# A change to a kernel

A Trainium2 kernel in raw Bass. Each change is traced through the code before it is run; then its result is given, and at the end why.

## The inputs

From the reference program:

~~~python
kernel_name = 'mk_conv_attn_hybrid_d4_conv_nhwc96_r4_de6c17'
~~~

The reference program's inputs, by name, type and shape:

~~~text
x: float32 [32, 56, 56, 24]
L0_conv_ln1_g: float32 [24]
L0_conv_ln1_b: float32 [24]
L0_conv_wq: float32 [24, 24]
L0_conv_wk: float32 [24, 24]
L0_conv_wv: float32 [24, 24]
L0_conv_wo: float32 [24, 24]
L0_conv_bo: float32 [24]
L0_conv_w1: float32 [24, 96]
L0_conv_b1: float32 [96]
L0_conv_w2: float32 [96, 24]
L0_conv_b2: float32 [24]
L0_conv_ln2_g: float32 [24]
L0_conv_ln2_b: float32 [24]
L1_conv_ln_w: float32 [24]
L1_conv_ln_b: float32 [24]
L1_conv_w_in: float32 [24, 96]
L1_conv_b_in: float32 [96]
L1_conv_conv_w: float32 [3, 3, 48, 24]
L1_conv_conv_b: float32 [24]
L2_attn_w1: float32 [48, 24]
L2_attn_bn1_gamma: float32 [48]
L2_attn_bn1_beta: float32 [48]
L2_attn_bn1_mean: float32 [48]
L2_attn_bn1_var: float32 [48]
L2_attn_r: float32 [48, 48]
L2_attn_i: float32 [48, 48]
L2_attn_rb: float32 [48]
L2_attn_ib: float32 [48]
L2_attn_w2: float32 [24, 48]
L2_attn_bn2_gamma: float32 [24]
L2_attn_bn2_beta: float32 [24]
L2_attn_bn2_mean: float32 [24]
L2_attn_bn2_var: float32 [24]
L2_ffn_W1: float32 [96, 24]
L2_ffn_b1: float32 [96]
L2_ffn_W2: float32 [24, 96]
L2_ffn_b2: float32 [24]
L3_attn_w1: float32 [48, 24]
L3_attn_bn1_gamma: float32 [48]
L3_attn_bn1_beta: float32 [48]
L3_attn_bn1_mean: float32 [48]
L3_attn_bn1_var: float32 [48]
L3_attn_r: float32 [48, 48]
L3_attn_i: float32 [48, 48]
L3_attn_rb: float32 [48]
L3_attn_ib: float32 [48]
L3_attn_w2: float32 [24, 48]
L3_attn_bn2_gamma: float32 [24]
L3_attn_bn2_beta: float32 [24]
L3_attn_bn2_mean: float32 [24]
L3_attn_bn2_var: float32 [24]
L3_ffn_W1: float32 [96, 24]
L3_ffn_b1: float32 [96]
L3_ffn_W2: float32 [24, 96]
L3_ffn_b2: float32 [24]
~~~

## The kernel

This version passes the check below. Parts that the changes do not touch are left out, as marked.

~~~python
import numpy as np
from contextlib import ExitStack
import concourse.bass as bass
from concourse import mybir
from concourse.alu_op_type import AluOpType as ALU
F32 = mybir.dt.float32
F16 = mybir.dt.float16
F8 = mybir.dt.float8e5
ACT = mybir.ActivationFunctionType
AX = mybir.AxisListType
B, HW, C = 32, 56, 24
NTOK = HW * HW
QI = 4
NQ = B // QI
RW = 32
WS, SHIFT, NH, DH = 7, 3, 3, 8
L = WS * WS
NW = HW // WS
TW = NW * L
HID = 96
HC = HID // RW
CI = 48
TR = 8
TT = TR * HW
# ... lines 25 to 30 stand in the diff
VW = DH + 1
PADL = 64
STEPS = NW * NW // 2
SIDE = PADL + L
HEADS_OF = [(0, 1), (2, 0), (1, 2)]
PADW = HW + 2
KEEP = [("center", 128), ("variance", 128), ("hmask", 3), ("wo", 128),
        ("bo", 1), ("b2", 1), ("cb", 1), ("f3", 2 * HW)]
NBN = 2 * (QI * CI + 2 * RW + 1)
RAW = [("d1", 128), ("d2", 128), ("wq", 128), ("wk", 128), ("wv", 3 * QI * 2 * VW), ("w1", HC * 128),
# ... lines 41 to 45 left out
       ("f1", 2 * HW), ("R0", PAIR), ("R1", PAIR), ("E0", 8 * PAIR), ("E1", 8 * PAIR)]
def offsets(table):
    at, out = 0, {}
# ... lines 49 to 65 left out
    at = GROUP_AT[g] + CR[g] * c
# ... lines 67 to 114 left out
def user_before(bank, k):
    same = [j for j in range(0 if k >= 0 else -NW, k) if bank(j) == bank(k)]
    return same[-1] if same else None
MLP_ORDER = [0, NW - 1] + list(range(1, NW - 1))
def rows_needed(i):
    rows = {(h - SHIFT) % HW // WS for h in range(TR * i, TR * i + TR)}
    return max(MLP_ORDER.index(w) for w in rows) + 1
def score_bank(k):
    return 2 if k < AHEAD and k % 2 else 0
def query_bank(u):
    return 6 if u else 5
def key_bank(u):
# ... lines 127 to 148 stand in the diff
    return n - scalar_fills(n)
FILLS = 2 * LAYER_STEPS
SC_FILLS, VE_FILLS = scalar_fills(FILLS), vector_fills(FILLS)
CHUNK = 6
def build_kernel(nc, x, keep, raw, g2, g4, out, nq=NQ):
    ctx = ExitStack()
    with ctx:
        def sb(name, shape, dt=F32):
            return ctx.enter_context(nc.sbuf_tensor(name, shape, dt))
# ... lines 158 to 170 stand in the diff
        sq = sb("sq", [128, 2, TT])
        lv = sb("lv", [128, 2, TT])
        rs = sb("rs", [128, 2, TT])
        wq = sb("wq", [128, 128])
        wk = sb("wk", [128, 128])
        wv = sb("wv", [128, 2, 2 * C])
        ident = sb("ident", [128, 128])
        spread = sb("spread", [128, 128])
        w1 = sb("w1", [128, HID])
        w2 = sb("w2", [HID, RW])
        wconv = sb("wconv", [128, 9, RW])
        mix1 = sb("mix1", [128, 2, QI * CI])
        mix2 = sb("mix2", [YR, 2, 2 * RW])
        ffn1 = sb("ffn1", [128, 2, HC, 128], F8)
        ffn2 = sb("ffn2", [128, 2, HC, 128], F8)
# ... lines 186 to 194 stand in the diff
        def K(name):
            at, n = KEEP_AT[name]
            return keep_sb[:, at:at + n]
        def R(name):
            at, n = RAW_AT[name]
            return area_h[:, at:at + n]
        xhc = xh[:, :].rearrange("p (w h) -> p w h", h=64)
        def part(area, at, *shape):
            n = int(np.prod(shape))
            v = area[:, at:at + n]
# ... lines 205 to 209 left out
        at = 0
        km, at = part(area_h, at, 2, NW, NH * L)
        qk, at = part(area_h, NTOK, 5, NW, PADL)
# ... lines 213 to 219 stand in the diff
        osb, at = part(area_y, 0, 2, TW)
        osn, at = part(area_y, at, 2, TW)
        lns, at = part(area_y, at, TW)
        rec, at = part(area_y, at, TW)
        assert at <= NTOK
        ring = area_z.rearrange("p (b u n) -> p b u n", b=2, n=NH * PADL)
        def value_blocks(b, jj):
            base = ring[64 * jj:64 * jj + L, b, :, 32 * jj:32 * jj + 1]
            return bass.AP(base.tensor, base.offset,
                           [*base.ap[0:1], [NH * PADL, 2 * NW], [PADL + DH, NH], [1, DH]])
        hid, _ = part(area_y, 0, 4, 2, TW)
        pad = area_t[:, 0:PADW * PADW].rearrange("p (h w) -> p h w", w=PADW)
        yc, at = [None, None], 0
        for g in range(GROUPS):
            yc[g], at = part(area_y, at, QI, CW[g])
# ... lines 235 to 246 stand in the diff
        at += HC * TT
        r16 = area_t[:, at:at + HC * TT // 2].bitcast(F16).rearrange("p (m n) -> p m n", m=HC)
        at += HC * TT // 2
        hq8 = area_t[:, at:at + HC * TT // 2].bitcast(F8).rearrange("p (b m n) -> p b m n", b=2, m=HC)
        at += HC * TT // 2
        o16 = area_t[:, at:at + TT].bitcast(F16).rearrange("p (b n) -> p b n", b=2)
        at += TT
        p16 = area_t[:, at:at + TT // 2].bitcast(F16)
        assert at + TT // 2 <= HW * PAIR
        loaded, tables_loaded = sem("weights_loaded"), sem("transform_tables_loaded")
        x_loaded, w2_loaded = sem("x_loaded"), sem("down_weights_loaded")
        stored = sem("quad_stored")
        su_pe, su_ve, su_sc = sem("setup_product"), sem("setup_vector"), sem("setup_root")
        centered, squared, var_made, logged, root, normed = (
            sem("centered"), sem("squared"), sem("variance_made"), sem("variance_logged"),
            sem("inverse_deviation"), sem("tile_normed"))
        q_made, k_made, v_made = sem("q_made"), sem("k_made"), sem("v_made")
        q_kept, k_kept, v_kept = sem("q_kept"), sem("k_kept"), sem("v_kept")
        q_masked, k_masked = sem("q_masked_by_head"), sem("k_masked_by_head")
        scored, maxed = sem("scores_made"), sem("row_max")
        max_turned, max_kept, max_rows = sem("max_turned"), sem("turned_max_kept"), sem("max_rows_written")
        cross, exped, weighed = sem("turned_scores_made"), sem("probs_ready"), sem("values_weighed")
# ... lines 269 to 275 stand in the diff
            sem("border_zeroed"), sem("conv_made"), sem("conv_negative_exp"), sem("conv_log"),
            sem("conv_sigmoid"), sem("silu_done"), sem("silu_at_its_image"), sem("conv_added"))
        terms_loaded, table_made, table_stored = (
# ... lines 279 to 284 stand in the diff
        f_up, f_half, f_relu, f_hid, f_down, f_out, f_bias, ffn_added = (
            sem("ffn_up"), sem("ffn_up_half"), sem("ffn_relu"), sem("ffn_hidden"), sem("ffn_down"),
            sem("ffn_down_half"), sem("ffn_biased"), sem("ffn_added"))
        passed_pe, passed_ve, passed_gp = sem("pe_passed"), sem("vector_passed"), sem("gpsimd_passed")
# ... lines 289 to 291 left out
        def _(sp):
            sp.dma_start(keep_sb[:, :], keep).then_inc(loaded, 16)
            sp.dma_start(area_h[:, 0:RAW_LOADED], raw[:, 0:RAW_LOADED]).then_inc(loaded, 16)
            sp.sem_inc(stored, 1)
            def load(q):
                sp.dma_start(xw[:, :], x[bass.ds(q, 1), :, :].rearrange("a p n -> (a p) n")
                             ).then_inc(x_loaded, 16)
            def store(q):
                for a, b in ((0, NT - 1), (NT - 1, NT)):
                    sp.wait_ge(ffn_added, q * 2 * NT + NT + b)
                    for j in range(QI):
                        sp.dma_start(out[bass.ds(q, 1), C * j:C * j + C, TT * a:TT * b].rearrange("a p n -> (a p) n"),
                                     xs[RW * j:RW * j + C, TT * a:TT * b]).then_inc(stored, 16)
            load(0)
            at = RAW_AT["m28"][0]
            sp.dma_start(m29[1:128, :], raw[0:127, at:at + QI * CI]).then_inc(m29_loaded, 16)
            sp.dma_start(m29[0:1, :], raw[127:128, at:at + QI * CI]).then_inc(m29_loaded, 16)
            at = RAW_AT["mix2_0"][0]
            for to, n, frm in ((0, CI, 0), (CI, 64 - CI, PAIR), (64, CI, CI)):
                sp.dma_start(down[to:to + n, :, :],
                             raw[frm:frm + n, at:at + 4 * RW].rearrange("p (l n) -> p l n", l=2)
                             ).then_inc(down_loaded, 16)
            for to, n, frm in ((0, HW, 0), (HW + 1, 64 - HW - 1, HW + 1), (64, HW, 0)):
                for u in range(2):
                    a, b = HW * u + frm, HW * u + frm + n
                    at = RAW_AT["f1"][0]
                    sp.dma_start(turns[to:to + n, u, :], raw[a:b, at:at + 2 * HW]).then_inc(terms_loaded, 16)
                    for l in range(2):
                        at = RAW_AT[f"R{l}"][0]
                        sp.dma_start(terms[to:to + n, l, u, :], raw[a:b, at:at + CI]).then_inc(terms_loaded, 16)
            for to in (HW, 64 + HW):
                for u in range(2):
                    sp.dma_start(turns[to:to + 1, u, :], g2[HW + u:HW + u + 1, 0, :]).then_inc(terms_loaded, 16)
                    for l in range(2):
                        at = RAW_AT[f"E{l}"][0] + PAIR * u
                        sp.dma_start(terms[to:to + 1, l, u, :], raw[0:1, at:at + CI]).then_inc(terms_loaded, 16)
            at = RAW_AT["w2"][0]
            for m in range(HC):
                sp.dma_start(w2[RW * m:RW * m + RW, :], raw[0:RW, at + 128 * m:at + 128 * m + RW]
# ... lines 331 to 341 stand in the diff
            def write_max_rows(q):
                for t in range(NW):
                    sp.wait_ge(max_kept, q * NW + t + 1)
                    sp.wait_ge(q_masked, q * NW + t + 1)
                    for j in range(QI):
                        g, jj = j // 2, j % 2
                        sp.dma_start(
                            qm[RW * j + 28:RW * j + 29, t % 3, :, :].rearrange("p w (h n) -> p (w h) n", n=L),
                            mxt[NW * NH * g:NW * NH * g + NW * NH, t % 2, PADL * jj:PADL * jj + L]
                        ).then_inc(max_rows, 16)
            def tables(q, between):
                if q == 0:
                    sp.wait_ge(max_rows, NW * 64)
                    load_transforms()
                sp.wait_ge(attended, q * NW + NW)
                sp.wait_ge(table_stored, 2 * CI // CHUNK * 16)
# ... lines 358 to 364 stand in the diff
                tables(q, lambda: load(q + 1))
                store(q)
            write_max_rows(nq - 1)
            tables(nq - 1, lambda: sp.sem_inc(x_loaded, 16))
            store(nq - 1)
            sp.wait_ge(stored, 1 + 32 * QI * nq)
# ... lines 371 to 378 stand in the diff
                    r = slice(64 * jj, 64 * jj + L)
                    for h, c in ((0, 24), (1, 25), (2, 26), (0, 27)):
                        o = PADL * h + RW * jj + c
# ... lines 382 to 387 stand in the diff
            gp.affine_select(ident[:, :], area_y[:, 0:128], [[-1, 128]], ALU.is_equal, 0.0,
                             base=0, channel_multiplier=1)
            gp.affine_select(spread[:, :].rearrange("p (j h d) -> p j h d", j=QI, h=RW // DH),
                             area_y[:, 0:128].rearrange("p (j h d) -> p j h d", j=QI, h=RW // DH),
                             [[-RW, QI], [-1, RW // DH], [0, DH]], ALU.is_equal, 0.0,
# ... lines 393 to 401 stand in the diff
                if n >= 1:
                    gp.wait_ge(table_stored, 16 * n)
                for u in range(2):
                    gp.tensor_tensor(
                        piece[:, u, :, :], terms[:, l, u, c0:c0 + CHUNK].unsqueeze(2).broadcast_to(whole),
                        turns[:, u, :].unsqueeze(1).broadcast_to(whole), ALU.mult).then_inc(table_made, 1)
                gp.wait_ge(table_made, 3 * n + 2)
                gp.tensor_tensor(piece[:, 0, :, :], piece[:, 0, :, :], piece[:, 1, :, :], ALU.add
                                 ).then_inc(table_made, 1)
                gp.wait_ge(table_made, 3 * n + 3)
                gp.dma_start(f1_all[l, :, 2 * HW * c0:2 * HW * (c0 + CHUNK)].rearrange("p (s n) -> p s n", n=2 * HW),
                             piece[:, 0, :, :]).then_inc(table_stored, 16)
            def input_pads():
# ... lines 415 to 426 stand in the diff
                gp.memset(pad[:, 0:1, :], 0.0)
                gp.memset(pad[:, HW + 1:HW + 2, :], 0.0)
                gp.memset(pad[:, 1:HW + 1, 0:1], 0.0)
# ... lines 430 to 433 left out
                for n_row, i in enumerate(MLP_ORDER):
                    gp.wait_ge(mlp_added, q * NW + n_row + 1)
                    gp.sem_inc(passed_gp, 1)
                    top = WS - SHIFT
                    rows = ((0, WS, WS * i + SHIFT),) if i < NW - 1 else (
# ... lines 439 to 441 left out
                    for a0, a1, h in rows:
                        for w0, we, b0, b1, c in cols:
                            n = (we - w0) * (b1 - b0)
                            ins = gp.tensor_copy(
                                ov[:, h:h + a1 - a0, c:c + n].rearrange("p h (w b) -> p h w b", b=b1 - b0),
# ... lines 447 to 463 stand in the diff
                at = h1[0:121, 0:1, 4 * j:4 * j + 1]
# ... lines 465 to 483 stand in the diff
            act.activation(R("var"), R("var"), ACT.Sqrt).then_inc(su_sc, 1)
            def square(q, which, i):
                k = LN_AT[which, i]
# ... lines 487 to 593 left out
            def mixer(q, l):
                for st in range(ST_FFN):
                    for j in range(ST_STEPS[st]):
                        n = step_of(l, st, j)
                        if on_scalar(n):
                            act.wait_ge(filled, q * FILLS + n + 1)
                            dst, src = mixer_move(st, j, n)
                            act.activation(dst, src, ACT.Relu if st in (ST_H, ST_F2) else ACT.Copy
                                           ).then_inc(sc_kept, 1)
            def ffn(q, l):
                for s in range(FFN_SLOTS):
# ... lines 605 to 617 left out
                    if 0 <= s - 1 < NT:
                        k = l * NT + s - 1
                        for m in range(HC):
# ... lines 621 to 623 left out
                            act.activation(a16[:, (s - 1) % 2, m, :], ps[:, 4 + m, 0:TT], ACT.Copy
# ... lines 625 to 633 left out
            for q in range(nq):
                window_attention(q)
                mlp(q)
                conv(q)
                for l in range(2):
                    mixer(q, l)
# ... lines 640 to 646 stand in the diff
                ve.wait_ge(su_ve, n_su[0])
            ve.wait_ge(loaded, 32)
            su(ve.tensor_scalar(R("var"), R("var"), EPS, None, ALU.add))
            ve.wait_ge(su_sc, 1)
            su(ve.reciprocal(R("var"), R("var")))
            su(ve.tensor_tensor(R("gamma"), R("gamma"), R("var"), ALU.mult))
            su(ve.tensor_tensor(R("mean"), R("mean"), R("gamma"), ALU.mult))
            su(ve.tensor_tensor(R("beta"), R("beta"), R("mean"), ALU.subtract))
            ve.wait_ge(down_loaded, 48)
            for l in range(2):
                a, b = l * QI * CI, (l + 1) * QI * CI
                su(ve.tensor_tensor(R("mean")[:, a:b], R("m28"), R("beta")[:, a:b], ALU.mult))
                su(ve.tensor_tensor(R("var")[:, a:b], R(f"mix1_{l}"), R("gamma")[:, a:b], ALU.mult))
                su(ve.tensor_tensor(mix1[:, l, :], R("var")[:, a:b], R("mean")[:, a:b], ALU.add))
                a = 2 * QI * CI + l * 2 * RW
                su(ve.tensor_tensor(mix2[:, l, :], down[0:YR, l, :],
                                    R("gamma")[0:YR, a:a + 2 * RW], ALU.mult))
# ... lines 664 to 696 left out
            def scale(q, which, i, o, **kw):
# ... lines 698 to 703 left out
                if kw:
                    ve.sem_inc(passed_ve, 1)
                ve.tensor_tensor(o, a, b, ALU.mult, **kw).then_inc(normed, 1)
# ... lines 707 to 713 left out
            def window_attention(q):
                for n in range(-8, STEPS + 5):
                    t, dw = n // 4, n % 4
                    k = n + AHEAD
                    if 0 <= k < STEPS:
# ... lines 719 to 722 left out
                        ve.tensor_reduce(
                            mx[0:SIDE, u % 2, :].rearrange("p (g c r) -> p g c r", g=2, c=4)[:, :, k % 4],
                            ps[0:SIDE, score_bank(k):score_bank(k) + 2, 0:6 * L].rearrange(
                                "p g (r n) -> p g r n", n=L),
                            AX.X, ALU.max).then_inc(maxed, 1)
                    if dw == 0 and 0 <= t - 2 < NW:
                        sl = slice(TW * (t - 2), TW * (t - 1))
                        ve.wait_ge(projected, q * NW + t - 1)
                        ve.scalar_tensor_tensor(xw[:, sl], ps[:, 5, 0:TW], K("bo"), xw[:, sl],
                                                ALU.add, ALU.add).then_inc(attended, 1)
                    if dw == 0 and 0 <= t - 3 < NW:
                        scale_windows(q, LN_WIN2, t - 3)
                    if dw == 1 and t + 2 < NW:
# ... lines 736 to 739 left out
                        ve.tensor_tensor(
                            km[:, u % 2, :, :].rearrange("p w (h n) -> p w h n", n=L),
                            ks[:, u % 3, :, 0:L].unsqueeze(2).broadcast_to([128, NW, NH, L]),
                            K("hmask").unsqueeze(1).unsqueeze(3).broadcast_to([128, NW, NH, L]),
                            ALU.mult).then_inc(k_masked, 1)
                    if dw == 2 and 0 <= t + 1 < NW:
# ... lines 746 to 752 stand in the diff
                            ins = ve.tensor_copy(
                                value_blocks(u % 2, jj),
                                ps[64 * jj:64 * jj + L, 7, 0:NW * 2 * C].rearrange(
                                    "p (u h d) -> p u h d", h=NH, d=DH))
                        ins.then_inc(v_kept, 1)
                    if dw == 3 and t + 2 < NW:
# ... lines 759 to 762 left out
                        ve.tensor_tensor(
                            qm[:, u % 3, :, :].rearrange("p w (h n) -> p w h n", n=L),
                            qs[:, u % 2, :, 0:L].unsqueeze(2).broadcast_to([128, NW, NH, L]),
                            K("hmask").unsqueeze(1).unsqueeze(3).broadcast_to([128, NW, NH, L]),
                            ALU.mult).then_inc(q_masked, 1)
                    if dw == 2 and 0 <= t - 1 < NW:
# ... lines 769 to 771 left out
                        ve.tensor_tensor(osn[:, (t - 1) % 2, :], osb[:, (t - 1) % 2, :], rec, ALU.mult
                                         ).then_inc(out_normed, 1)
            def mlp(q):
                for i in range(NW):
# ... lines 776 to 778 left out
                    ve.scalar_tensor_tensor(xw[:, sl], ps[:, down_bank(i), 0:TW], K("b2"), xw[:, sl],
                                            ALU.add, ALU.add).then_inc(mlp_added, 1)
            def conv(q):
                for i in range(NT):
                    scale_conv(q, i)
                for g in range(GROUPS):
                    for p in range(2):
# ... lines 786 to 788 left out
                        ve.scalar_tensor_tensor(o, ps[:, 4 * g + 2 * p:4 * g + 2 * p + 2, 0:CW[g]], K("cb"), o,
                                                ALU.add, ALU.mult).then_inc(silued, 1)
                    for c in range(CHUNKS):
                        sl = chunk_rows(g, c)
                        ve.wait_ge(conv_moved, (q * GROUPS + g) * CHUNKS + c + 1)
                        ve.tensor_tensor(xs[:, sl], xs[:, sl], ps[:, 4 * g + c, 0:CW[g]], ALU.add
# ... lines 795 to 799 left out
            def mixer(q, l):
                for st in range(ST_FFN):
                    for j in range(ST_STEPS[st]):
# ... lines 803 to 810 stand in the diff
                            ins.then_inc(ve_kept, 1)
            def ffn(q, l):
                o = l * (HC + 1)
                for s in range(FFN_SLOTS):
                    if s < NT:
                        n = step_of(l, ST_FFN, s)
                        ve.wait_ge(filled, q * FILLS + n + 1)
                        sl = slice(TT * s, TT * s + TT)
                        ve.scalar_tensor_tensor(xs[:, sl], ps[:, 7, 0:TT], bn_bias[:, l:l + 1],
                                                xs[:, sl], ALU.add, ALU.add).then_inc(ve_kept, 1)
                    if 0 <= s - 1 < NT:
                        scale(q, LN_FFN(l), s - 1, xq8[:, TT * (s - 1):TT * s], saturate=False)
# ... lines 823 to 826 left out
                    if 0 <= s - 2 < NT:
# ... lines 828 to 831 left out
                        ve.tensor_scalar(p16, o16[:, s % 2, :], fb[:, o + HC:o + HC + 1], None,
                                         ALU.add).then_inc(f_bias, 1)
                        ve.wait_ge(f_bias, q * 2 * NT + k + 1)
                        sl = slice(TT * (s - 2), TT * (s - 1))
                        ve.tensor_tensor(xs[:, sl], xs[:, sl], p16, ALU.add).then_inc(ffn_added, 1)
                    if 0 <= s - 1 < NT:
                        b, k = (s - 1) % 2, l * NT + s - 1
                        for m in range(HC):
# ... lines 840 to 842 left out
                            ve.tensor_scalar(r16[:, m, :], a16[:, b, m, :], fb[:, o + m:o + m + 1],
                                             0.0, ALU.add, ALU.max).then_inc(f_relu, 1)
                        ve.wait_ge(f_relu, (q * 2 * NT + k + 1) * HC)
                        if k >= 2:
                            ve.wait_ge(f_down, q * 2 * NT + k - 1)
                        ve.sem_inc(passed_ve, 1)
# ... lines 849 to 854 stand in the diff
                mlp(q)
                conv(q)
                for l in range(2):
# ... lines 858 to 860 left out
        def _(pe):
            def mm(o, a, b, start=True, stop=True):
                return pe.matmul(o, a, b, start=start, stop=stop)
            pe.wait_ge(loaded, 32)
            mm(ps[:, 0, 0:128], R("d1"), R("wq")).then_inc(su_pe, 1)
            mm(ps[:, 0, 128:256], R("d1"), R("wk")).then_inc(su_pe, 1)
            mm(ps[:, 0, 256:256 + 3 * QI * 2 * VW], R("d1"), R("wv")).then_inc(su_pe, 1)
            mm(ps[:, 1, 0:HC * 128], R("d2"), R("w1")).then_inc(su_pe, 1)
            mm(ps[0:CI, 1, HC * 128:HC * 128 + RW], R("win")[0:RW, :], R("d3")[0:RW, :]).then_inc(su_pe, 1)
            def conv_weights():
                pe.wait_ge(su_ve, N_WIN)
                mm(ps[:, 0, 0:9 * RW], R("d1")[0:CI, :], R("conv")[0:CI, :]).then_inc(su_pe, 1)
            def keep_busy(bank, n):
# ... lines 874 to 892 left out
            def norm(q, which):
# ... lines 894 to 901 left out
                pe.wait_ge(pads_ready, 3)
            def first_keys(q):
                xt = xh[:, 0:TW]
                mm(ps[:, key_bank(0), 0:TW], wk[:, :], xt).then_inc(k_made, 1)
                mm(ps[:, query_bank(0), 0:TW], wq[:, :], xt).then_inc(q_made, 1)
            def window_attention(q):
                def quadrants(bank, still, moving, w, dst):
                    for j in range(QI):
                        g, jj = j // 2, j % 2
                        r = slice(RW * j, RW * j + RW)
                        ins = mm(ps[PADL * jj:PADL * jj + PADL, bank + g, dst:dst + NH * L],
# ... lines 913 to 919 stand in the diff
                    t, dw = n // 4, n % 4
                    k = n + AHEAD
                    if 0 <= k < STEPS:
# ... lines 923 to 930 left out
                        pe.sem_inc(passed_pe, 1)
                        for i in range(2):
                            ins = quadrants(score_bank(k), qs[:, u % 2], km[:, u % 2], 2 * (k % 4) + i, NH * L * i)
                        ins.then_inc(scored, 1)
                    if 0 <= n < STEPS:
# ... lines 936 to 941 left out
                        pe.sem_inc(passed_pe, 1)
# ... lines 943 to 962 left out
                    if dw == 0 and 1 <= t + 2 < NW:
# ... lines 964 to 969 left out
                        mm(ps[:, 7, 0:TW], wk[:, :], xt).then_inc(k_made, 1)
# ... lines 971 to 974 left out
                        mm(ps[:, 6, 0:TW], wq[:, :], xt).then_inc(q_made, 1)
                    if dw == 1 and 0 <= t - 1 < NW:
# ... lines 977 to 979 left out
                        mm(ps[:, 5, 0:TW], spread[:, :], osb[:, (t - 1) % 2, :]).then_inc(sum_spread, 1)
# ... lines 981 to 992 left out
                    if dw == 3 and 0 <= t - 1 < NW:
                        pe.wait_ge(out_normed, q * NW + t)
                        mm(ps[:, 5, 0:TW], K("wo"), osn[:, (t - 1) % 2, :]).then_inc(projected, 1)
# ... lines 996 to 1004 left out
            def mlp(q):
                pe.wait_ge(w2_loaded, 16 * HC)
                for i in range(NW + 1):
                    if i < NW:
# ... lines 1009 to 1014 left out
                        for p in range(2):
# ... lines 1016 to 1018 left out
                            pe.sem_inc(passed_pe, 1)
# ... lines 1020 to 1024 left out
                    if i >= 1:
# ... lines 1026 to 1029 left out
                        pe.sem_inc(passed_pe, 1)
# ... lines 1031 to 1034 left out
            def conv(q):
# ... lines 1036 to 1038 left out
                def tap(g, n):
                    dy, dx = n // 3, n % 3
                    pe.sem_inc(passed_pe, 1)
# ... lines 1042 to 1048 left out
                def move(g):
                    pe.wait_ge(silued, (q * GROUPS + g + 1) * 2)
                    pe.sem_inc(passed_pe, 1)
# ... lines 1052 to 1097 left out
                move(1)
                for i in range(1, NT):
                    variance_mix(i)
                    if i + 2 < NT:
# ... lines 1102 to 1112 stand in the diff
                    pe.wait_ge(ve_kept, q * VE_FILLS + vector_fills(n))
                f3 = K("f3").rearrange("p (r n) -> p r n", r=2)
                keep_busy(5, 2)
                pe.wait_ge(normed, ln_count(q, LN_AT[LN_MIX(l), NT - 1]))
                pe.wait_ge(extra, q * 2 + l + 1)
                for j in range(ST_STEPS[ST_H]):
                    n = step_of(l, ST_H, j)
                    bank_free(n)
                    pe.sem_inc(passed_pe, 1)
                    for i in range(4):
                        w = 4 * j + i
                        for g in range(2):
                            r = slice(64 * g, 64 * g + 64)
                            ins = mm(ps[r, bank_of(n), PAIR * i:PAIR * i + PAIR],
                                     xhc[r, w, :], mix1[r, l, PAIR * g:PAIR * g + PAIR])
# ... lines 1128 to 1187 stand in the diff
                    if s < NT:
                        if s >= 3:
                            pe.wait_ge(f_out, q * 2 * NT + l * NT + s - 2)
                        elif s >= 1:
                            pe.wait_ge(ve_kept, q * VE_FILLS + vector_fills(step_of(l, ST_FFN, s)))
# ... lines 1193 to 1200 stand in the diff
                        pe.wait_ge(f_half, (q + 1) * 2 * NT * HC)
                        first_keys(q + 1)
                    if 0 <= s - 1 < NT:
# ... lines 1204 to 1208 left out
                    if 0 <= s - 2 < NT:
                        i = s - 2
                        k = q * 2 * NT + l * NT + i
                        if s < NT:
                            pe.wait_ge(ve_kept, q * VE_FILLS + vector_fills(step_of(l, ST_FFN, s) + 1))
# ... lines 1214 to 1216 left out
                        pe.sem_inc(passed_pe, 1)
                        for m in range(HC):
                            ins = mm(ps[:, 7, 0:TT], ffn2[:, l, m, :], hq8[:, i % 2, m, :],
                                     start=m == 0, stop=m == HC - 1)
                        ins.then_inc(f_down, 1)
                    if 0 <= s - 1 < NT:
# ... lines 1223 to 1227 left out
                        for m in range(HC):
                            if i >= 1:
                                pe.wait_ge(f_half, (k - 1) * HC + m + 1)
                            pe.sem_inc(passed_pe, 1)
                            mm(ps[:, 4 + m, 0:TT], ffn1[:, l, m, :], xq8[:, TT * i:TT * i + TT]
                               ).then_inc(f_up, 1)
                    if s < NT:
                        pe.wait_ge(ve_kept, q * VE_FILLS + vector_fills(step_of(l, ST_FFN, s) + 1))
# ... lines 1236 to 1257 left out
    at, n = offsets(table)
# ... lines 1259 to 1278 left out
def _constants():
# ... lines 1280 to 1299 left out
    w, k1, k2 = np.ogrid[:HW, :HW, :HW]
    a = 2 * np.pi * (w * (k1 + HW * k2) % NTOK) / NTOK
    g2 = np.zeros((120, HW, 2, HW))
# ... lines 1303 to 1305 left out
    k1, n2, n1 = np.ogrid[:HW, :HW, :HW]
    a = 2 * np.pi * (k1 * (n2 + HW * n1) % NTOK) / NTOK
    g4 = np.zeros((120, HW, HW))
# ... lines 1309 to 1315 left out
def kernel(**inputs):
# ... lines 1317 to 1319 left out
    c, g2, g4 = _constants()
# ... lines 1321 to 1397 left out
~~~

## The check

Each version is built for the chip and then run in the instruction-level simulator with its race detector on. The run must end, and the outputs must be finite and agree with the reference within bounds. A version can fail by a data race, a semaphore race, a deadlock, NaN or inf, wrong values, a read of memory that it has not written, or a refusal by the build. The simulator fills memory that was never written with NaN and refuses most reads of bytes that still belong to an earlier tile.

## Change 1, to the kernel above

~~~diff
--- before.py
+++ after.py
@@ -25,6 +25,7 @@
 NT = HW // TR
 EPS = 1e-5
 BIG = 1e30
+LARGE = 3.4028234e38
 AHEAD = 6
 PAIR = 2 * CI
 YR = 64 + CI
@@ -127,22 +128,38 @@
     return 7 if u else 4
 def down_bank(i):
     return 6 + (i + 1) % 2
-ST_H, ST_F1, ST_F2 = 0, 1, 2
-ST_STEPS = [HW // 4, 2 * CI // 4, 2 * HW // 4, PAIR // 8, HW // 8, PAIR // 8, HW // 8, NT]
-ST_FFN = 7
+ST_H, ST_F1, ST_F2, ST_I1, ST_I2, ST_FFN = range(6)
+FOLDS = 14
+HALF = HW // 2 + 1
+ST_STEPS = [HW // 4, CI // 4, FOLDS + 2, 2 * CI // 8, HW // 4, NT]
 MIX_STEPS = sum(ST_STEPS[:ST_FFN])
 LAYER_STEPS = sum(ST_STEPS)
-def ST_I1(a):
-    return 3 + 2 * a
-def ST_I2(a):
-    return 4 + 2 * a
 def step_of(l, stage, j=0):
     return l * LAYER_STEPS + sum(ST_STEPS[:stage]) + j
+def stage_of(n):
+    n %= LAYER_STEPS
+    for stage, steps in enumerate(ST_STEPS):
+        if n < steps:
+            return stage, n
+        n -= steps
 def bank_of(n):
-    return n % LAYER_STEPS % 8
+    stage, j = stage_of(n)
+    if stage == ST_F2 and j >= FOLDS:
+        return 2 * ((j - 2) % 4) + 1
+    if stage in (ST_F1, ST_F2):
+        return 2 * (j % 4)
+    return j % 8
+def step_before(n):
+    stage, j = stage_of(n)
+    if stage == ST_F2 and j >= FOLDS:
+        return None
+    deep = 4 if stage in (ST_F1, ST_F2) else 8
+    return n - deep if j >= deep else None
 def on_scalar(n):
-    n %= LAYER_STEPS
-    return n < MIX_STEPS and n % 2 == 0
+    stage, j = stage_of(n)
+    if stage == ST_F2:
+        return j >= FOLDS
+    return stage != ST_FFN and j % 2 == 0
 def scalar_fills(n):
     return sum(on_scalar(i) for i in range(n))
 def vector_fills(n):
@@ -158,13 +175,14 @@
         def sem(name):
             return ctx.enter_context(nc.semaphore(name))
         keep_sb = sb("keep_sb", [128, KEEP_N])
-        g2_sb = sb("g2_sb", [121, HW, 3 * HW])
+        g2_sb = sb("g2_sb", [120, HALF, 3 * HW])
         turns = sb("turns", [121, 2, 2 * HW])
         terms = sb("terms", [121, 2, 2, CI])
         piece = sb("piece", [121, 2, CHUNK, 2 * HW])
         f1_all = nc.dram_tensor("f1_all", (2, 121, CI * 2 * HW), F32, kind="Internal").ap()
         spike = sb("spike", [128, 1])
-        g4_sb = sb("g4_sb", [120, HW, HW])
+        g4_sb = sb("g4_sb", [122, HW, 2, HW])
+        clip = sb("clip", [112, 2])
         xw = sb("xw", [128, NTOK])
         xs = sb("xs", [128, NTOK])
         act_bias = sb("act_bias", [128, 2])
@@ -186,9 +204,9 @@
         fb8 = sb("fb8", [128, 2 * (HC + 1)], F8)
         fb = sb("fb", [128, 2 * (HC + 1)])
         bn_bias = sb("bn_bias", [128, 2])
-        area_hz = sb("area_hz", [128, 2 * 64 * PAIR])
+        area_hz = sb("area_hz", [128, 2 * NTOK + 64 * PAIR])
         area_ty = sb("area_ty", [128, HW * PAIR + NTOK + HW * 64])
-        area_h, area_z = area_hz[:, 0:64 * PAIR], area_hz[:, 64 * PAIR:]
+        area_h, area_z = area_hz[:, 0:2 * NTOK], area_hz[:, 2 * NTOK:]
         area_t, area_y = area_ty[:, 0:HW * PAIR], area_ty[:, HW * PAIR:HW * PAIR + NTOK]
         xh = area_ty[:, HW * PAIR + NTOK:]
         ps = ctx.enter_context(nc.psum_tensor("ps", [128, 8, 512], F32))
@@ -213,7 +231,7 @@
         qs, ks = qk[:, 0:2], qk[:, 2:5]
         mx, at = part(area_h, at, 2, 2 * NW * NH)
         mxt, at = part(area_h, at, 2, SIDE)
-        assert at <= 64 * PAIR
+        assert at <= 2 * NTOK
         qm, at = part(area_t, 0, 3, NW, NH * L)
         pt, at = part(area_t, at, 2, 2, 6 * L)
         assert at <= HW * PAIR
@@ -235,12 +253,16 @@
         assert at <= NTOK
         h1 = area_h[:, 0:CI * 120].rearrange("p (s w) -> p s w", w=120)
         f1s = area_z[:, 0:CI * 2 * HW].rearrange("p (s n) -> p s n", n=2 * HW)
-        zz = [area.rearrange("p (s k) -> p s k", k=64) for area in (area_h, area_z)]
+        zz = [area_h[:, CI * 2 * HALF * a:CI * 2 * HALF * (a + 1)].rearrange("p (s k) -> p s k", k=HALF)
+              for a in range(2)]
+        def zcols(a, c, m):
+            at = 2 * HALF * (CI * a + c)
+            return area_h[0:112, at:at + m]
         vv = area_t[:, :].rearrange("p (n s) -> p n s", s=PAIR)
         tt = area_ty[:, 0:2 * HW * PAIR].rearrange("p (r k s) -> p r k s", r=2, s=PAIR)
         m29, at = part(area_t, 0, QI * CI)
         down, at = part(area_t, at, 2, 2 * RW)
-        yy = [area_y[:, :], area_h[:, 0:NTOK]]
+        yy = area_h[:, 0:2 * NTOK].rearrange("p (g n) -> p g n", g=2)
         xq8 = area_t[:, 0:NTOK // 4].bitcast(F8)
         at = NTOK // 4
         a16 = area_t[:, at:at + HC * TT].bitcast(F16).rearrange("p (b m n) -> p b m n", b=2, m=HC)
@@ -269,7 +291,8 @@
         out_kept, sum_spread, sum_logged, sum_inverted = (
             sem("pair_out_kept"), sem("sums_spread"), sem("sum_logged"), sem("sum_inverted"))
         out_normed, projected, attended = sem("out_normed"), sem("projected"), sem("attention_added")
-        ring_ready, pads_ready = sem("value_ring_zeroed"), sem("mixer_pads_zeroed")
+        ring_ready, pads_ready = sem("value_ring_zeroed"), sem("ring_area_zeroed")
+        gaps_zeroed, signs_made = sem("last_table_zeroed"), sem("turn_signs_made")
         up_made, geglu, down_made, mlp_added, reordered = (
             sem("mlp_up"), sem("gelu_done"), sem("mlp_down"), sem("mlp_added"), sem("tile_reordered"))
         border, conved, neg_exped, log1ped, sigmoided, silued, conv_moved, conv_added = (
@@ -279,6 +302,7 @@
             sem("terms_loaded"), sem("table_product"), sem("table_stored"))
         table_loaded, m29_loaded, down_loaded = (
             sem("table_loaded"), sem("spike_rows_loaded"), sem("mixer_down_weights_loaded"))
+        half_folded = sem("back_half_clipped")
         extra, filled, sc_kept, ve_kept = (
             sem("input_pads_set"), sem("mixer_filled"), sem("mixer_kept_by_scalar"),
             sem("mixer_kept_by_vector"))
@@ -331,11 +355,13 @@
                              ).then_inc(w2_loaded, 16)
             def load_transforms():
                 for r in (0, 64):
-                    sp.dma_start(g2_sb[r:r + HW + 1, :, HW:3 * HW], g2[0:HW + 1, :, :]).then_inc(tables_loaded, 16)
-                    sp.dma_start(g2_sb[r:r + HW, :, 0:HW], g2[64:64 + HW, :, 0:HW]).then_inc(tables_loaded, 16)
-                    sp.dma_start(g2_sb[r + HW:r + HW + 1, :, 0:HW], g2[HW + 2:HW + 3, :, 0:HW]
-                                 ).then_inc(tables_loaded, 16)
-                sp.dma_start(g4_sb[:, :, :], g4).then_inc(tables_loaded, 16)
+                    sp.dma_start(g2_sb[r:r + HW, :, HW:3 * HW], g2[0:HW, 0:HALF, :]).then_inc(tables_loaded, 16)
+                    sp.dma_start(g2_sb[r:r + HW, :, 0:HW], g2[64:64 + HW, 0:HALF, 0:HW]).then_inc(tables_loaded, 16)
+                sp.wait_ge(gaps_zeroed, 1)
+                for r in (0, 64):
+                    for g in range(2):
+                        sp.dma_start(g4_sb[r + HALF * g:r + HALF * (g + 1), :, g, :], g4[r:r + HALF, :, :]
+                                     ).then_inc(tables_loaded, 16)
             def load_table(q, l):
                 sp.dma_start(f1s[0:121, :, :], f1_all[l].rearrange("p (s n) -> p s n", n=2 * HW)
                              ).then_inc(table_loaded, 16)
@@ -358,7 +384,7 @@
                 load_table(q, 0)
                 sp.wait_ge(reordered, q * NW + NW)
                 between()
-                sp.wait_ge(filled, q * FILLS + step_of(0, ST_I2(1)))
+                sp.wait_ge(filled, q * FILLS + step_of(0, ST_F2))
                 load_table(q, 1)
             for q in range(nq - 1):
                 write_max_rows(q)
@@ -371,8 +397,9 @@
         @block.gpsimd
         def _(gp):
             def zero_ring():
-                gp.memset(qk[:, :, :, L:PADL], 0.0)
                 gp.memset(area_z, 0.0).then_inc(pads_ready, 1)
+            def zero_key_pads():
+                gp.memset(qk[:, :, :, L:PADL], 0.0).then_inc(ring_ready, 1)
             def ones_in_ring():
                 gp.sem_inc(passed_gp, 1)
                 for jj in range(2):
@@ -382,6 +409,7 @@
                         ins = gp.memset(ring[r, :, :, o:o + 1], 1.0)
                 ins.then_inc(ring_ready, 1)
             gp.wait_ge(su_ve, N_SETUP_VE)
+            zero_key_pads()
             zero_ring()
             gp.memset(area_y[:, 0:128], 1.0).then_inc(pads_ready, 1)
             gp.wait_ge(pads_ready, 2)
@@ -393,9 +421,20 @@
                              base=-C, channel_multiplier=1).then_inc(pads_ready, 1)
             gp.wait_ge(pads_ready, 3)
             ones_in_ring()
+            gp.wait_ge(ring_ready, 2)
+            gp.memset(g4_sb[:, :, :, :], 0.0).then_inc(gaps_zeroed, 1)
+            gp.wait_ge(gaps_zeroed, 1)
+            gp.memset(clip[:, :], 0.0).then_inc(signs_made, 1)
+            gp.wait_ge(signs_made, 1)
+            gp.affine_select(clip[:, 0:1], clip[:, 0:1], [[0, 1]], ALU.is_ge, -LARGE,
+                             base=HW - 1, channel_multiplier=-1)
+            gp.affine_select(clip[:, 1:2], clip[:, 1:2], [[0, 1]], ALU.is_ge, LARGE,
+                             base=-HW, channel_multiplier=1).then_inc(signs_made, 1)
             gp.wait_ge(loaded, 32)
-            gp.wait_ge(ring_ready, 1)
             gp.wait_ge(terms_loaded, 30 * 16)
+            back = turns[:, :, HW + HALF:2 * HW]
+            gp.tensor_scalar(back, back, -1.0, None, ALU.mult).then_inc(signs_made, 1)
+            gp.wait_ge(signs_made, 3)
             whole = [121, CHUNK, 2 * HW]
             for n in range(2 * CI // CHUNK):
                 l, c0 = n // (CI // CHUNK), CHUNK * (n % (CI // CHUNK))
@@ -415,12 +454,6 @@
                 gp.memset(xhc[:, 1:HW, HW:64], 0.0)
                 gp.memset(xhc[:, 0, HW + 1:64], 0.0)
                 gp.tensor_copy(xhc[:, 0, HW:HW + 1], spike[:, :]).then_inc(extra, 1)
-            def middle_pads(q, l):
-                gp.wait_ge(filled, q * FILLS + step_of(l, ST_F2))
-                gp.sem_inc(passed_gp, 1)
-                for z in zz:
-                    ins = gp.memset(z[:, :, HW:64], 0.0)
-                ins.then_inc(pads_ready, 1)
             for q in range(nq):
                 gp.wait_ge(attended, q * NW + NW)
                 gp.sem_inc(passed_gp, 1)
@@ -447,17 +480,18 @@
                                 xv[:, i, a0:a1, w0:we, b0:b1])
                     ins.then_inc(reordered, 1)
                 input_pads()
-                middle_pads(q, 0)
-                gp.wait_ge(filled, q * FILLS + step_of(0, ST_I1(0)))
+                gp.wait_ge(filled, q * FILLS + step_of(0, ST_I1))
                 gp.sem_inc(passed_gp, 1)
                 input_pads()
-                middle_pads(q, 1)
-                gp.wait_ge(filled, q * FILLS + step_of(1, ST_I2(1)))
+                gp.wait_ge(filled, q * FILLS + step_of(1, ST_I2))
                 gp.sem_inc(passed_gp, 1)
                 zero_ring()
-                gp.wait_ge(pads_ready, 3 + 3 * q + 3)
+                gp.wait_ge(pads_ready, 3 + q + 1)
                 ones_in_ring()
-                gp.wait_ge(ring_ready, q + 2)
+                gp.wait_ge(filled, q * FILLS + FILLS)
+                gp.sem_inc(passed_gp, 1)
+                zero_key_pads()
+                gp.wait_ge(ring_ready, 2 * q + 4)
         def mixer_move(stage, j, n):
             bank = bank_of(n)
             if stage == ST_H:
@@ -465,19 +499,22 @@
                 dst = bass.AP(at.tensor, at.offset, [*at.ap[0:1], [64, 2], [120, CI], [1, 4]])
                 return dst, ps[0:121, bank, 0:4 * PAIR].rearrange("p (w a s) -> p a s w", a=2, s=CI)
             if stage == ST_F1:
-                s0 = CI * (j % 2) + 4 * (j // 2)
-                return (tt[0:120, :, :, s0:s0 + 4].rearrange("p r k s -> p (r k) s"),
-                        ps[0:120, bank, 0:TT].rearrange("p (s n) -> p n s", n=2 * HW))
+                return (tt[0:120, :, :, 8 * j:8 * j + 8].rearrange("p r k (s g) -> p (r k) s g", g=2),
+                        ps[0:120, bank:bank + 2, 0:TT].rearrange("p g (s n) -> p n s g", n=2 * HW))
             if stage == ST_F2:
-                k0 = 4 * (j // 2)
-                return (zz[j % 2][0:112, :, k0:k0 + 4],
-                        ps[0:112, bank, 0:4 * PAIR].rearrange("p (k s) -> p s k", s=PAIR))
-            a = (stage - 3) // 2
-            if stage == ST_I1(a):
-                return (vv[0:120, :, 8 * j:8 * j + 8],
-                        ps[0:120, bank, 0:TT].rearrange("p (s n) -> p n s", n=HW))
-            return (yy[a][0:YR, :].rearrange("p (h w) -> p h w", w=HW)[:, :, 8 * j:8 * j + 8],
-                    ps[0:YR, bank, 0:TT].rearrange("p (w h) -> p h w", h=HW))
+                return (zz[j % 2][0:112, :, 0:HALF:HALF - 1].rearrange("p s k -> p k s"),
+                        ps[0:112, bank, 256:256 + 2 * PAIR].rearrange("p (k s) -> p k s", k=2))
+            if stage == ST_I1:
+                c = 8 * (j // 2)
+                return (vv[0:122, :, CI * (j % 2) + c:CI * (j % 2) + c + 8],
+                        ps[0:122, bank, 0:TT].rearrange("p (s n) -> p n s", n=HW))
+            return (yy[0:YR, :, :].rearrange("p g (h w) -> p (g h) w", w=HW)[:, :, 4 * j:4 * j + 4],
+                    ps[0:YR, bank, 0:TT].rearrange("p (w h) -> p h w", h=2 * HW))
+        def folded(j, n):
+            w = min(4, HALF - 2 - 4 * (j // 2))
+            dst = zz[j % 2][0:112, :, 1 + 4 * (j // 2):1 + 4 * (j // 2) + w]
+            src = ps[0:112, bank_of(n):bank_of(n) + 2, :].rearrange("p b (i s) -> p s (b i)", i=2)
+            return dst, src[:, PAIR:2 * PAIR, 0:w], src[:, 0:PAIR, 0:w]
         @block.scalar
         def _(act):
             act.wait_ge(su_ve, 1)
@@ -640,7 +677,7 @@
                     ffn(q, l)
         @block.vector
         def _(ve):
-            n_su = [0]
+            n_su, n_half = [0], [0]
             def su(ins):
                 n_su[0] += 1
                 ins.then_inc(su_ve, 1)
@@ -746,7 +783,7 @@
                         u = t + 1
                         ve.wait_ge(v_made, q * NW + u + 1)
                         if u == 0:
-                            ve.wait_ge(ring_ready, q + 1)
+                            ve.wait_ge(ring_ready, 2 * q + 2)
                         if u >= 2:
                             ve.wait_ge(weighed, q * STEPS + 4 * u - 4)
                         for jj in range(2):
@@ -803,8 +840,17 @@
                         n = step_of(l, st, j)
                         if not on_scalar(n):
                             ve.wait_ge(filled, q * FILLS + n + 1)
+                            if st == ST_F2:
+                                dst, back, front = folded(j, n)
+                                ve.tensor_scalar(dst, back, clip[:, 0:1], clip[:, 1:2], ALU.max, ALU.min
+                                                 ).then_inc(half_folded, 1)
+                                n_half[0] += 1
+                                ve.wait_ge(half_folded, n_half[0])
+                                ve.scalar_tensor_tensor(dst, front, 0.0, dst, ALU.max, ALU.add
+                                                        ).then_inc(ve_kept, 1)
+                                continue
                             dst, src = mixer_move(st, j, n)
-                            if st in (ST_H, ST_F2):
+                            if st == ST_H:
                                 ins = ve.tensor_scalar(dst, src, 0.0, None, ALU.max)
                             else:
                                 ins = ve.tensor_copy(dst, src)
@@ -849,6 +895,7 @@
                         ve.tensor_copy(hq8[:, b, :, :], r16, saturate=False).then_inc(f_hid, 1)
             for i in range(NW):
                 scale_windows(0, LN_FIRST, i)
+            ve.wait_ge(signs_made, 2)
             for q in range(nq):
                 window_attention(q)
                 scale_windows(q, LN_WIN2, NW - 1)
@@ -913,7 +960,7 @@
                                  still[r, w, :], moving[r, w, :])
                     return ins
                 pe.wait_ge(normed, q * LN_N + NW)
-                pe.wait_ge(ring_ready, q + 1)
+                pe.wait_ge(ring_ready, 2 * q + 2)
                 if q >= 1:
                     pe.wait_ge(f_out, q * 2 * NT)
                 for n in range(-8, STEPS + 4):
@@ -1102,11 +1149,12 @@
                         center_mix(i + 2)
             def mixer(q, l):
                 def bank_free(n):
-                    if n % LAYER_STEPS >= 8:
-                        if on_scalar(n - 8):
-                            pe.wait_ge(sc_kept, q * SC_FILLS + scalar_fills(n - 7))
+                    k = step_before(n)
+                    if k is not None:
+                        if on_scalar(k):
+                            pe.wait_ge(sc_kept, q * SC_FILLS + scalar_fills(k + 1))
                         else:
-                            pe.wait_ge(ve_kept, q * VE_FILLS + vector_fills(n - 7))
+                            pe.wait_ge(ve_kept, q * VE_FILLS + vector_fills(k + 1))
                 def all_kept(n):
                     if scalar_fills(n):
                         pe.wait_ge(sc_kept, q * SC_FILLS + scalar_fills(n))
@@ -1128,60 +1176,62 @@
                     ins.then_inc(filled, 1)
                 all_kept(step_of(l, ST_F1))
                 pe.wait_ge(table_loaded, q * 32 + l * 16 + 16)
-                for j in range(0, ST_STEPS[ST_F1], 2):
+                for j in range(ST_STEPS[ST_F1]):
                     n = step_of(l, ST_F1, j)
                     bank_free(n)
-                    bank_free(n + 1)
                     pe.sem_inc(passed_pe, 1)
                     for i in range(4):
-                        c, o = 2 * j + i, 2 * HW * i
+                        c, o = 4 * j + i, 2 * HW * i
                         for g in range(2):
                             r = slice(64 * g, 64 * g + HW + 1)
-                            ins = mm(ps[0:120, bank_of(n + g), o:o + 2 * HW], h1[r, c, :], f1s[r, c, :])
-                            if i == 3:
-                                ins.then_inc(filled, 1)
+                            ins = mm(ps[0:120, bank_of(n) + g, o:o + 2 * HW], h1[r, c, :], f1s[r, c, :])
+                    ins.then_inc(filled, 1)
                 all_kept(step_of(l, ST_F2))
-                pe.wait_ge(tables_loaded, 16 * 7)
-                for j in range(0, ST_STEPS[ST_F2], 2):
+                pe.wait_ge(tables_loaded, 16 * 8)
+                def spectrum(k1, bank, o, moving):
+                    for r in range(2):
+                        for a in range(2):
+                            rows = slice(64 * a, 64 * a + HW)
+                            b = tt[rows, r, k1:HW - k1 + 1:HW - 2 * k1, :] if moving == 2 else tt[rows, r, k1, :]
+                            ins = mm(ps[0:112, bank + 2 * a, o:o + moving * PAIR],
+                                     g2_sb[rows, k1, HW - HW * r:3 * HW - HW * r], b, start=r == 0, stop=r == 1)
+                            if r == 1:
+                                yield ins
+                for j in range(0, FOLDS, 2):
                     n = step_of(l, ST_F2, j)
                     bank_free(n)
                     bank_free(n + 1)
                     pe.sem_inc(passed_pe, 1)
+                    last = min(4, HALF - 2 - 2 * j) - 1
+                    for i in range(last + 1):
+                        for ins in spectrum(2 * j + 1 + i, bank_of(n) + i // 2, 256 * (i % 2), 2):
+                            if i == last:
+                                ins.then_inc(filled, 1)
+                for ins in spectrum(0, bank_of(step_of(l, ST_F2, FOLDS)), 256, 1):
+                    pass
+                for ins in spectrum(HALF - 1, bank_of(step_of(l, ST_F2, FOLDS)), 256 + PAIR, 1):
+                    ins.then_inc(filled, 1)
+                all_kept(step_of(l, ST_I1))
+                for j in range(ST_STEPS[ST_I1]):
+                    n = step_of(l, ST_I1, j)
+                    bank_free(n)
+                    pe.sem_inc(passed_pe, 1)
+                    for i in range(8):
+                        c, o = 8 * (j // 2) + i, HW * i
+                        mm(ps[0:64, bank_of(n), o:o + HW], zcols(j % 2, c, 64), f3[0:112, 0, :])
+                        ins = mm(ps[64:122, bank_of(n), o:o + HW], zcols(j % 2, c, 2 * HALF), f3[0:112, 1, :])
+                    ins.then_inc(filled, 1)
+                all_kept(step_of(l, ST_I2))
+                for j in range(ST_STEPS[ST_I2]):
+                    n = step_of(l, ST_I2, j)
+                    bank_free(n)
+                    pe.sem_inc(passed_pe, 1)
                     for i in range(4):
-                        k1 = 2 * j + i
-                        for r in range(2):
-                            for a in range(2):
-                                rows = slice(64 * a, 64 * a + HW)
-                                ins = mm(ps[0:112, bank_of(n + a), PAIR * i:PAIR * i + PAIR],
-                                         g2_sb[rows, k1, HW - HW * r:3 * HW - HW * r],
-                                         tt[rows, r, k1, :], start=r == 0, stop=r == 1)
-                                if i == 3 and r == 1:
-                                    ins.then_inc(filled, 1)
-                for a in range(2):
-                    if a == 0:
-                        all_kept(step_of(l, ST_I1(0)))
-                        pe.wait_ge(pads_ready, 3 + 3 * q + l + 1)
-                    for j in range(ST_STEPS[ST_I1(a)]):
-                        n = step_of(l, ST_I1(a), j)
-                        bank_free(n)
-                        for i in range(8):
-                            s, o = 8 * j + i, HW * i
-                            mm(ps[0:64, bank_of(n), o:o + HW], zz[a][0:112, s, :], f3[0:112, 0, :])
-                            ins = mm(ps[64:120, bank_of(n), o:o + HW], zz[a][0:112, s, 0:HW],
-                                     f3[0:112, 1, :])
-                        ins.then_inc(filled, 1)
-                    all_kept(step_of(l, ST_I2(a)))
-                    for j in range(ST_STEPS[ST_I2(a)]):
-                        n = step_of(l, ST_I2(a), j)
-                        bank_free(n)
-                        pe.sem_inc(passed_pe, 1)
-                        for i in range(8):
-                            n2 = 8 * j + i
-                            mm(ps[0:64, bank_of(n), HW * i:HW * i + HW],
-                               vv[0:120, n2, 0:64], g4_sb[:, n2, :])
-                            ins = mm(ps[64:YR, bank_of(n), HW * i:HW * i + HW],
-                                     vv[0:120, n2, CI:PAIR], g4_sb[:, n2, :])
-                        ins.then_inc(filled, 1)
+                        n2, o = 4 * j + i, 2 * HW * i
+                        b = g4_sb[:, n2, :, :].rearrange("p g h -> p (g h)")
+                        mm(ps[0:64, bank_of(n), o:o + 2 * HW], vv[0:122, n2, 0:64], b)
+                        ins = mm(ps[64:YR, bank_of(n), o:o + 2 * HW], vv[0:122, n2, CI:PAIR], b)
+                    ins.then_inc(filled, 1)
                 all_kept(step_of(l, ST_FFN))
             def ffn(q, l):
                 for s in range(FFN_SLOTS):
@@ -1193,8 +1243,8 @@
                         for g in range(2):
                             for a in range(2):
                                 o = 64 * g + RW * a
-                                ins = mm(ps[o:o + RW, 7, 0:TT], mix2[:, l, RW * g:RW * g + RW],
-                                         yy[a][0:YR, TT * s:TT * s + TT])
+                                ins = mm(ps[o:o + RW, 7, 0:TT], mix2[:, l, RW * a:RW * a + RW],
+                                         yy[0:YR, g, TT * s:TT * s + TT])
                         ins.then_inc(filled, 1)
                     if l == 1 and s == NT + 1 and q + 1 < nq:
                         pe.wait_ge(normed, ln_count(q, LN_AT[LN_WIN1, 0]))
~~~

### Trace

1. The hunks, in order.
   - Constants: `LARGE`, `FOLDS` = 14, `HALF` = 29, and new `ST_STEPS` = [14, 12, 16, 12, 14, 7]. `bank_of` and `on_scalar` are rewritten, and `stage_of` and `step_before` are added.
   - SBUF: `g2_sb` and `g4_sb` are reshaped, `clip` is added, and `area_h` grows to 6272 columns.
   - Views: `zz` is packed with k=29, `zcols` is added, and `yy` lies wholly in `area_h`.
   - Semaphores: `gaps_zeroed`, `signs_made` and `half_folded` are added. `ring_ready` and `pads_ready` are recounted.
   - SP: transforms load in eight DMAs, and the second table load waits on `ST_F2`.
   - GpSimd: key pads are split from the ring, `clip` is made, and part of `turns` is negated. `middle_pads` is removed.
   - Moves: F1, F2, I1 and I2 are rewritten, and `folded` is added.
   - Vector and PE: folding loops are added, `ring_ready` waits become `2*q + 2`, and the down product swaps g and a.

2. Space. `g2_sb` goes from 37632 to 19488 bytes per partition, `g4_sb` from 12544 to 25088, and `area_hz` from 49152 to 49664; `clip` adds 8. The net is a drop of 5080 bytes, so nothing overflows. `area_z` keeps 6144 columns, so the ring and `f1s` (5376) fit.

3. Does folding preserve the values? Frequency k1+56·k2 pairs with (56-k1)+56·(55-k2). Negating `turns[:, :, HW + HALF:2 * HW]` conjugates the first transform for k1 = 29..55, bias row included. The slice `k1:HW-k1+1:HW-2*k1` gives k1 and 56-k1 (27, 29 at the last), front first. The real part needs relu(front)+max(back,0) and the imaginary part relu(front)+min(back,0). `clip` column 0 is 0 for p≤55 and `-LARGE` after; column 1 is `LARGE` for p≤55 and 0 after. Bins 0 and 28 pair within themselves and are kept whole. The algebra closes.

4. Are the new tables filled? `g2_sb` receives rows 0..55 and 64..119. `g4_sb` receives rows 0..28 and 64..92 for g=0, and 29..57 and 93..121 for g=1. Rows 58..63 are zero from the memset, and SP waits `gaps_zeroed` before overwriting. The count is 4+4 = 8, matching `16 * 8`.

5. `zcols(1, 47, 64)` starts at 58·95 = 5510 and ends at 5574, six columns past `zz`. Columns 5568..5573 are `h1` s=46, w=48..53, which ST_H wrote on 121 partitions. They are finite, and meet zero rows of `g4_sb`. PE fills rows 0..63 and 64..121 before `ps[0:122, bank, ...]` is read, so that access is sound.

6. Channel layout. F1 stores s = 2c+g. `zcols(a,c)` takes s = 2c and 2c+1, so rows 0..28 and 29..57 are the two g. I1 stores column 48a+c, and I2 gives rows by a and columns by g. The down product uses `mix2[:, l, RW * a:...]` with `yy[0:YR, g, ...]`, written at 64g+32a, the same partition of each image.

7. Lifetimes. `yy` overwrites `zz` only after `all_kept(step_of(l, ST_I2))`. ST_H of layer 1 is evacuated after `filled`, with PE's reads of `yy` earlier in its order; the Trainium skill states that MATMULs complete in program order. `zero_key_pads` waits `q * FILLS + FILLS`, so `yy` is finished. `zero_ring` waits for I2 of layer 1, past the last F1 read of `f1s`.

8. Counts. `ring_ready` is 2 after setup and gains 2 per quad, as the waits ask. `pads_ready` is 3, then 4+q. `signs_made` reaches 2 after both selects: the skill says each Pool core runs its queue in order, so completion of the second on all cores covers the first. `half_folded` separates the write and the in-place reuse of `dst`. `filled` gains 14, 12, 14+2, 12, 14 and 7 per layer, matching `ST_STEPS`.

9. Operands. The vector fold reads one PSUM tensor plus SBUF scalars. The second fold takes `front` from PSUM and `dst` from SBUF, so there is a single PSUM input each time. F1 widths are 448 columns and F2 pieces 192 within 256-column halves; no output leaves its bank.

10. F2 banks. For j=0, banks 0,1 serve a=0 and 2,3 serve a=1; for j=2 they are 4..7; j=4 returns to 0..3 after `bank_free` waits for `ve_kept` of step j-4. These trips are ordered.

11. The last F2 trips. At j=12, `bank_of` gives 0, and `last` is 2. k1=25 and 26 go to bank 0 and k1=27 to bank 1 columns 0..191; a=1 uses banks 2 and 3. Then `bank_of(step_of(l, ST_F2, FOLDS))` is `2 * ((14 - 2) % 4) + 1` = 1, and PE writes k1=0 and 28 at columns 256..447 of banks 1 and 3. Is there a wait between? `step_before` returns `None` for j≥14, and PE does not call `bank_free` there: `for ins in spectrum(0, ...)` follows directly on the matmuls that raise `filled`.

12. At that moment Vector, released by the same `filled`, reads `ps[0:112, bank_of(n):bank_of(n) + 2, :]` for step 12: bank 1 for k1=27, twice, and bank 3 for step 13. The columns are disjoint, so bytes do not overlap and the `start` flag clears only bits. Bank and quadrants are the same, however. The skill's PSUM page states that a TensorE write and a VectorE read of one bank and quadrant collide even at disjoint columns. Nothing orders the pair. ScalarE's reads of steps 14 and 15 in banks 1 and 3 are likewise unordered with Vector's folds.

13. Can anything earlier order them? `bank_free` for steps 12 and 13 waits only for steps 8 and 9 to be kept. `all_kept(step_of(l, ST_I1))` comes after the writes. The suspicion stands on every trip of both layers.

14. Weighing. Values, counts, space and lifetimes close. The unordered PE write and Vector read in banks 1 and 3 at the end of F2 are the one fault found, met first in layer 0 of quad 0. The forecast is a PSUM bank conflict. The doubt is whether the check works by bank or by bytes, since the columns are disjoint.

Verdict before the run: it fails with a data race (chance of passing: 42 in 100).

### Result

The version failed with a data race.

~~~text
PsumBankConflict: PSUM bank conflict (core 0): DVE READ(ps) and the earlier PE WRITE(ps) both use PSUM bank 1, partitions 0-31, and nothing orders them: the earlier instruction is PE instruction #1841 and engine DVE is only synchronized with PE instructions through #1833.
Prior Instruction I-17890 :  PE Matmult out=[dt.float32@ps_set+864:[[4096, 112], [1, 96]]] in=[dt.float32@area_ty_set+8064:[[12096, 56], [1, 96]], dt.float32@g2_sb_set+4704:[[4872, 56], [1, 112]]] start_tensor_calc=False stop_tensor_calc=True tile_size=(64, 128) tile_position=(0, 0)  update:S[mixer_filled]++1
Current Instruction I-9437 : DVE TensorScalarPtr wait:S[mixer_filled]>=39 out=[dt.float32@area_hz_set+25:[[12416, 112], [29, 96], [1, 3]]] in=[dt.float32@ps_set+96:[[4096, 112], [1, 96], [256, 3]], dt.float32@clip_set:[[2, 112], [1, 1]], dt.float32@clip_set+1:[[2, 112], [1, 1]]] op0=AluOpType.max reverse0=False op1=AluOpType.min reverse1=False apply_transpose=False is_tensor_scalar_addr=False is_scalar_tensor_tensor=False is_tensor_tensor_scan=False negate_second_output=False  update:S[back_half_clipped]++1
~~~

## Trying a fix

Steps 11 to 13 found it: bank 1, the PE write at `ps_set+864` (column 352, k1=28) and DVE's fold waiting `mixer_filled` >= 39 (step 12). A repair needs banks already drained: 4 and 6, once steps 10 and 11 are kept, which also separates ScalarE from Vector.

~~~diff
--- before.py
+++ after.py
@@ -145,6 +145,4 @@
 def bank_of(n):
     stage, j = stage_of(n)
-    if stage == ST_F2 and j >= FOLDS:
-        return 2 * ((j - 2) % 4) + 1
     if stage in (ST_F1, ST_F2):
         return 2 * (j % 4)
@@ -152,6 +150,4 @@
 def step_before(n):
     stage, j = stage_of(n)
-    if stage == ST_F2 and j >= FOLDS:
-        return None
     deep = 4 if stage in (ST_F1, ST_F2) else 8
     return n - deep if j >= deep else None
@@ -1208,4 +1204,7 @@
                             if i == last:
                                 ins.then_inc(filled, 1)
+                bank_free(step_of(l, ST_F2, FOLDS))
+                bank_free(step_of(l, ST_F2, FOLDS + 1))
+                pe.sem_inc(passed_pe, 1)
                 for ins in spectrum(0, bank_of(step_of(l, ST_F2, FOLDS)), 256, 1):
                     pass
~~~

Steps 14 and 15 now take banks 4 and 6, and `bank_free` waits for Vector to keep steps 10 and 11 before PE writes them. Vector's last folds read banks 0 to 3, so PE and ScalarE stay clear of them. No count of `filled`, `sc_kept` or `ve_kept` changes, and Vector needs nothing later from PE, so no deadlock arises. The remaining risk is a fault further on, in I1, I2 or the values, which this one hid. Chance of passing: 80 in 100.

The patched version failed with a data race.

~~~text
RaceCondition: Serialization hazard (Pool instruction with Q7 core 0 writing SBUF partitions 64-79 then Pool instruction with Q7 core 4 writing SBUF partitions 64-79): the earlier instruction is Pool instruction #133 and engine Pool is only synchronized with Pool instructions through #125 when the current instruction issues; two Q7 cores both reading, or both writing, the same 16 SBUF partitions at the same time can corrupt data and hang the Pool engine (seen on trn2 hardware). Make the Pool engine wait for the earlier instruction's completion before it issues the current one.
Earlier instruction:
I-840 :  PL Memset out=[dt.float32@area_hz_set+800955:[[12416, 49], [192, 32]]] mode=Const constant=1065353216  update:S[value_ring_zeroed]++1
Current instruction:
[cut]
~~~

### A second try, on top of the first

The PSUM conflict is gone; another fault that it hid now shows. Pool #133 is the last memset of `ones_in_ring`: 800955 = 64 * 12416 + 6272 + 59, that is partition 64, ring column 59 (jj=1, h=0, c=27). Its operand starts at partition 64, so Q7 core 0 writes partitions 64-79. The current instruction is cut; it is likely the `qk` memset of `zero_key_pads`, which starts at partition 0, so core 4 serves those partitions. At the end of a quad, Pool waits `pads_ready`, runs the eight memsets (#126 to #133), then waits only `filled` before `zero_key_pads`, the call the change set there; `ring_ready` is awaited afterwards. The repair has to await 2 * q + 3 first. Setup already waits `ring_ready` 2 before its next memset.

~~~diff
--- before.py
+++ after.py
@@ -485,4 +485,5 @@
                 gp.wait_ge(pads_ready, 3 + q + 1)
                 ones_in_ring()
+                gp.wait_ge(ring_ready, 2 * q + 3)
                 gp.wait_ge(filled, q * FILLS + FILLS)
                 gp.sem_inc(passed_gp, 1)
~~~

`ring_ready` stands at 2 * q + 2 when quad q begins, and `ones_in_ring` makes it 2 * q + 3, so the new wait covers its memsets up to the last, which carries the increment, and can always be met. The increment of `zero_key_pads` comes after that wait, and the waits of PE and Vector keep their counts. The first patch is unchanged. What remains is a further hidden fault, in the later quads or in the values. Chance of passing: 82 in 100.

The patched version passed the check.

The run confirms that both reported faults are gone and the values hold; it was not run on a chip. The patch cures both. It adds two orders: PE writes k1 = 0 and 28 only after Vector keeps steps 10 and 11, and Pool awaits its ones before `zero_key_pads`. The cut message's current instruction, taken as likely, follows from the code: after the ones of a quad, the memset of `zero_key_pads` is the only Pool compute instruction before the wait for `ring_ready` at 2 * q + 4, and setup waits `ring_ready` 2 right after its ones. No run tested the second patch without the first.

## Why change 1 failed

The PSUM page of the Trainium skill gives the first rule: two engines conflict by bank and 32-partition quadrant, so disjoint columns do not help. Before the change, the banks cycled by eight and `bank_free` was called for the F2 steps, so each awaited the step eight back.

The second rule comes from the second message: Q7 cores are counted from the operand's start partition, so a memset starting at partition 64 and a later one starting at 0 can put two cores on the same partitions. Pool must wait for the first to complete. Before the change, the `qk` memset stood in `zero_ring`, ahead of the `pads_ready` wait and the ones.

A chip would be harmed where the PSUM accesses overlap in time: that page reports `PSUM_COLLISION` and wrong read data. The second message reports corrupt data or a hung Pool engine for the other hazard, seen on trn2.

The trace in hindsight. Steps 11 to 13 decided the first fault, and the result settles the doubt in step 14: the check goes by bank, not by bytes. The ScalarE reads that step 12 names belong to the same fault. In the patched version they are in banks 4 and 6, away from the folds of steps 12 and 13 in banks 0 to 3.

Steps 7, 8 and 14 stopped short. The `ring_ready` counts in step 8 are right, and the `filled` wait in step 7 does protect `yy`. Neither asks whether the ones are complete when `zero_key_pads` issues, so "the one fault found" in step 14 was not the only one there.

Recounted, the space net of -5080 bytes, the span 5510 to 5574, the eight table loads, and the fills 14, 12, 16, 12, 14, 7 agree with the code.

To carry over. When a change packs extra matmul outputs into the unused columns of a PSUM bank, check that every access of another engine to that bank and quadrant is ordered before or after the PE write, and that two other engines' accesses there are ordered with each other. Disjoint columns give no order, and a helper that returns `None` for a step whose bank has an earlier user drops the order unless something else, such as the `all_kept` before a stage, covers that user. When it moves a Pool compute instruction, compare its start partition and range with those of the Pool compute instructions whose completion no wait or drain of Pool between the two covers, since a right semaphore total does not show that each wait comes early enough.
